# A change to a kernel

A Trainium2 kernel in raw Bass. Each change is traced through the code before it is run; then its result is given, and at the end why.

## The inputs

The reference program's inputs, by name, type and shape:

~~~text
x: float32 [3125, 128]
src: int32 [100000]
dst: int32 [100000]
L0_gnn_Wl0: float32 [128, 256]
L0_gnn_bl0: float32 [256]
L0_gnn_Wr0: float32 [128, 256]
L0_gnn_Wl1: float32 [256, 128]
L0_gnn_bl1: float32 [128]
L0_gnn_Wr1: float32 [256, 128]
L0_gnn_scale0: float32 []
L0_gnn_scale1: float32 []
L1_gnn_in_W: float32 [128, 128]
L1_gnn_in_b: float32 [128]
L1_gnn_dn_W: float32 [3, 128, 128]
L1_gnn_dn_b: float32 [3, 128]
L1_gnn_dn_g: float32 [3, 128]
L1_gnn_dn_beta: float32 [3, 128]
L1_gnn_pool_w: float32 [3, 128]
L1_gnn_bot_W: float32 [128, 128]
L1_gnn_bot_b: float32 [128]
L1_gnn_up_W: float32 [3, 256, 128]
L1_gnn_up_b: float32 [3, 128]
L1_gnn_up_g: float32 [3, 128]
L1_gnn_up_beta: float32 [3, 128]
L1_gnn_out_W: float32 [128, 128]
L1_gnn_out_b: float32 [128]
~~~

## The kernel

This version passes the check below. Parts that the changes do not touch are left out, as marked.

~~~python
from contextlib import ExitStack
import concourse.bass as bass
from concourse import mybir
ALU = mybir.AluOpType
ACT = mybir.ActivationFunctionType
AX = mybir.AxisListType
F32 = mybir.dt.float32
F16 = mybir.dt.float16
BF16 = mybir.dt.bfloat16
FP8 = mybir.dt.float8e4
I32 = mybir.dt.int32
U32 = mybir.dt.uint32
P = 128
NODES, FEAT, EDGES = 3125, 128, 100000
TILES = -(-NODES // P)
TAIL = NODES - (TILES - 1) * P
PAD = TILES * P
BLOCKS = 7
BLOCK = 448
COLS = BLOCKS * BLOCK
assert NODES <= COLS <= PAD
WIN = 8
# ... lines 23 to 35 left out
BATCH_PAIRS = BATCH // 2
# ... lines 37 to 40 left out
BLOCK_BATCHES = BLOCK // (BATCH * WIN)
FIRST_SUMS = 4
# ... lines 43 to 45 left out
CHECK_LAG = 4
FITS = 7
EP, EC = 125, 800
DMA = 16
# ... lines 50 to 65 left out
PACKINGS = 2
LEVEL_TILES = tuple(-(-n // P) for n in LAYOUT_NODES)
PITCH = (PAD,) + tuple(n + P for n in LAYOUT_NODES[1:])
COL_BLOCKS = (tuple((b * BLOCK, BLOCK) for b in range(BLOCKS)), ((0, 391), (391, 391), (782, 390), (1172, 390))) + (((0, 391), (391, 390)),) * 2
PASSES = (((0, 4), (4, 6), (6, BLOCKS)), ((0, 2), (2, 3), (3, 4)), ((0, 1), (1, 2)), ((0, 1), (1, 2)))
X_PARTS = ((4 * P, HALF, NODES), (3 * P, 8 * P, LEVEL_NODES[1]), (2 * P, LEVEL_NODES[2]))
MOST_DEGREE_ROOT = 20.0
assert MOST_DEGREE_ROOT ** 2 > SLOTS + 1
# ... lines 74 to 79 stand in the diff
    return [(t, min(3, tiles - t)) for t in range(0, tiles, 3)]
def gather_groups(level):
    return fours(LEVEL_TILES[level + 1])
def store_groups(level):
    return {13: [(0, 5), (5, 4), (9, 4)], 7: [(0, 4), (4, 3)]}[LEVEL_TILES[level + 1]]
def half_units(level):
    units = []
    for g, (m0, n) in enumerate(store_groups(level)):
# ... lines 88 to 99 left out
def before(counts, i):
    return sum(counts[:i])
# ... lines 102 to 111 left out
WHOLE_STEPS = (4096, 256, 16, 1)
INDEX_STEPS = WHOLE_STEPS[1:]
def score_keys(level):
    return [(2 * level + half, WHOLE_STEPS) for half in range(2)]
def tie_keys(level):
    return [k for lv in range(level - 1, -1, -1) for k in score_keys(lv)] + [(6, INDEX_STEPS)]
def gnn_kernel(nc, a, out):
    with ExitStack() as ctx:
        def sb(name, shape, dt):
            return ctx.enter_context(nc.sbuf_tensor(name, shape, dt))
        def sem(name):
            return ctx.enter_context(nc.semaphore(name))
        def dram(name, shape, dt):
            return nc.dram_tensor(name, shape, dt, kind="Internal").ap()
        edges = dram("edges", (EDGES,), I32)
        edge_table = dram("edge_table", (ROWS, SLOTS), I32)
        dk_dram = dram("dk_dram", (4, 2 * TILES, P), F32)
# ... lines 129 to 135 stand in the diff
        region1, region2 = region12[:, 0:6400], region12[:, 6400:12800]
        region34 = sb("region34", [P, 12800], F32)
        parts, region3 = region34[:, 0:6400], region34[:, 6400:12800]
# ... lines 139 to 151 left out
        slot_parts = sb("slot_parts", [P, 2, TILES], I32)
# ... lines 153 to 156 left out
        node_of = sb("node_of", [P, 3, LEVEL_TILES[1]], U32)
        d_up = sb("d_up", [P, PACKINGS, LEVEL_TILES[1]], F32)
# ... lines 159 to 172 left out
        keys = sb("keys", [P, 7, TILES], F32)
# ... lines 174 to 179 left out
        block_stats = keys[:, 0:2, :].rearrange("p k t -> p (k t)")[:, 0:6 * BLOCKS].rearrange("p (b k) -> p b k", k=6)
        flag = sb("flag", [P, 1], I32)
        tie = sb("tie", [P, 1], I32)
# ... lines 183 to 185 left out
        words = adj[:, :].bitcast(F32)
        gen_cols = words[:, 0:COLS]
        gen_hot = words[:, 3200:3200 + COLS // 2].bitcast(BF16)
        gen_rows = words[:, 4800:5056].bitcast(F16)
        gen_kept = words[:, 5100:8300].bitcast(F16).rearrange("p (t c) -> p t c", t=TILES)
        gen_degrees = words[:, 8300:8300 + PAD]
        gen_src = words[:, 11500:11501].bitcast(I32)
        gen_spare = words[:, 11504:11505]
        gen_all_src, gen_all_dst = (words[:, 12000 + EC * k:12000 + EC * (k + 1)].bitcast(I32) for k in range(2))
        gen_dst_f = words[:, 11502:11503]
        gen_nodes = words[:, 11510:11510 + TILES]
# ... lines 197 to 220 left out
        new_squares = region3[:, 5008:5008 + 3 * BLOCK].rearrange("p (r n) -> p r n", r=3)
# ... lines 222 to 230 left out
        dst_in, src_in, packed = (region1[0:EP, EC * k:EC * (k + 1)].bitcast(I32) for k in range(3))
        last_window, last_f = region1[0:EP, 3456:3456 + LASTS].bitcast(I32), region1[0:EP, 3488:3488 + LASTS]
# ... lines 233 to 235 left out
        edge_rows = region2[:, 3200:3200 + GROUPS * SLOTS].bitcast(I32).rearrange("p (g s) -> p g s", g=GROUPS)
# ... lines 237 to 244 left out
        excess_junk = region3[:, 5008:5008 + TILES * BATCH * WIN // 2].bitcast(FP8).rearrange("p (t n) -> p t n", t=TILES)
        adj_words = adj[:, :].bitcast(U32).rearrange("p (t n) -> p t n", t=TILES)
        def r34(at, words):
# ... lines 248 to 262 stand in the diff
        level_agg = {("in", 0): agg_t, ("dn", 0): agg_t, ("dn", 1): r34(1664, 1562), ("dn", 2): r34(3100, 781), ("bot", 3): r34(2100, 781),
                     ("up", 2): r34(3100, 781), ("up", 1): r34(1664, 1562), ("up", 0): r34(1664, COLS), ("out", 0): agg_t}
        level_squares = {("dn", 0): squares, ("dn", 1): r34(3354, 1562), ("dn", 2): r34(3881, 781),
                         ("up", 2): r34(3881, 781), ("up", 1): r34(3354, 1562), ("up", 0): r34(4800, COLS)}
        level_parts = [r34(at, n * P).bitcast(F16).rearrange("p (t k f) -> p t k f", t=n, k=2) for at, n in zip((0, 0, 0, 1100), LEVEL_TILES)]
        level_d = [d_all, r34(6618, 1562), r34(6618, 781), r34(6618, 781)]
        level_diag = [None] + [r34(at, n * P).rearrange("p (t n) -> p t n", t=n) for at, n in ((8180, 13), (7400, 7), (7400, 7))]
        up_diag = r34(11100, 13 * P).rearrange("p (t n) -> p t n", t=13)
# ... lines 271 to 277 stand in the diff
        abs_in = r34(11200, P).rearrange("p (s f) -> p s f", s=1)
        abs_up = r34(11200, 2 * P).rearrange("p (s f) -> p s f", s=2)
        psum = ctx.enter_context(nc.psum_tensor("psum", [P, 8, 512], F32))
# ... lines 281 to 348 left out
        totals_in = sem("totals_in")
        totals_out = sem("totals_out")
        hw_ready = sem("hw_ready")
# ... lines 352 to 361 stand in the diff
        final_ready = sem("final_ready")
        final_turned = sem("final_turned")
        w2_ready = sem("w2_ready")
        stored = sem("stored")
        more_consts = sem("more_consts")
        adj_stored = sem("adj_stored")
        node_rows_out = sem("node_rows_out")
        keys_ready = sem("keys_ready")
        nodes_stored = sem("nodes_stored")
        tile_counted = sem("tile_counted")
        counts_out = sem("counts_out")
        ranks_ready = sem("ranks_ready")
        picks_ready = sem("picks_ready")
# ... lines 375 to 380 stand in the diff
        dve_turn_done = sem("dve_turn_done")
        act_turned = sem("act_turned")
        dve_turned = sem("dve_turned")
# ... lines 384 to 421 left out
        C_TILES = [LEVEL_TILES[c[1] + (c[0] == "up" and c[1] < PACKINGS)] for c in CONVS]
# ... lines 423 to 425 left out
        X_ENDS = [tuple(COL_BLOCKS[0][b1 - 1][0] + BLOCK for _, b1 in PASSES[0]) if c[0] == "in" else () if c[0] == "out"
# ... lines 427 to 430 left out
        ups = [i for i, c in enumerate(CONVS) if c[0] == "up" and c[1] < PACKINGS]
        ACT_TURNS, DVE_TURNS = ([turn_counts(lv)[e][1] for lv in range(PACKINGS)] for e in range(2))
# ... lines 433 to 435 left out
        SKIP_GROUPS = [len((threes if lv == 0 else fours)(LEVEL_TILES[lv])) for lv in range(PACKINGS)]
# ... lines 437 to 443 left out
        SRC_GATHERS = [[n for _, n in store_groups(lv)] + [0] * 3 for lv in range(PACKINGS)]
        ROW_GATHERS = [[len(range(2 * g, min(2 * g + 2, LEVEL_TILES[lv + 1]))) for g in range(7)] for lv in range(PACKINGS)]
        HALF_STORES = [[len(half_parts(lv)) * ((len(store_groups(lv)) + 1 - k) // 2) for k in range(2)] for lv in range(PACKINGS)]
        def x_arrived(i, t):
            return before(C_X, i) + 1 + sum(end <= t * P for end in X_ENDS[i][:-1])
        def src_arrived(level, g):
            return DMA * sum(SRC_GATHERS[lv][g] for lv in range(level + 1))
        def rows_arrived(turn, g):
            return DMA * sum(ROW_GATHERS[k][g] for k in range(turn + 1))
        def half_saved(level, g):
            return DMA * (before([h[g % 2] for h in HALF_STORES], level) + len(half_parts(level)) * (g // 2 + 1))
        def src_block(level, m):
            at, words = gathered_src[level]
            return region12[:, at + m * words:at + (m + 1) * words]
        def dst_block(level, n):
# ... lines 459 to 465 stand in the diff
            return LEVEL_TILES[level] * 2 * (b1 - b0)
        def half_rows(level, g):
            words = store_groups(level)[g][1] * P // 4
            return r34(half_at[level][g % 2], LEVEL_TILES[level] * words).rearrange("p (d w) -> p d w", w=words)
        def turn_unit(level, u):
# ... lines 471 to 473 left out
            if u < len(halves):
                g, d0, count, at, n = halves[u]
                to = half_rows(level, g).bitcast(FP8)[:, d0:d0 + count, at * P:(at + n) * P]
                return e, k, bank, to, psum[:, bank, 0:count * n * P].rearrange("p (d n) -> p d n", d=count)
            n, g = full_units(level)[u - len(halves)]
            m0, count = gather_groups(level)[g]
            to = packed_adj[level + 1][:, m0:m0 + count, n * P:(n + 1) * P]
            return e, k, bank, to, psum[:, bank, 0:count * P].rearrange("p (d n) -> p d n", d=count)
# ... lines 482 to 499 left out
        def _(sp):
# ... lines 501 to 514 left out
            def store_tiles(t0, t1):
                sp.dma_start(out[t0 * P:t1 * P, :].rearrange("(t p) f -> p t f", p=P),
                             nodebuf[:, t0 * P:t1 * P].rearrange("p (t f) -> p t f", f=FEAT)).then_inc(stored, DMA)
# ... lines 518 to 525 stand in the diff
                sp.dma_start(dk_dram[0], dk_rows).then_inc(dk_out, DMA)
                sp.wait_ge(dk_out, DMA)
                row = dk_dram[0].rearrange("(v t) p -> v (t p)", v=2)
                sp.wait_ge(proj_done, 2 * TILES)
                sp.wait_ge(blocks_out, BLOCKS * FIRST_UNIT)
                sp.dma_start(d_all, row[0:1, 0:COLS].broadcast_to((P, COLS))).then_inc(db_in, DMA)
# ... lines 532 to 538 stand in the diff
                            last = max(u for u, unit in enumerate(units) if unit[0] == g and unit[1] < d1) + 1
                            sp.wait_ge(act_turned, before(ACT_TURNS, lv) + (last + 1) // 2)
                            sp.wait_ge(dve_turned, before(DVE_TURNS, lv) + last // 2)
                            sp.dma_start(half_table[lv].rearrange("(d p) w -> p d w", p=P)[:, d0:d1, m0 * P // 4:(m0 + n) * P // 4],
                                         half_rows(lv, g).bitcast(I32)[:, d0:d1, :]).then_inc(half_stored[g % 2], DMA)
                    if lv < PACKINGS - 1:
                        sp.wait_ge(act_turned, before(ACT_TURNS, lv + 1))
                        sp.wait_ge(dve_turned, before(DVE_TURNS, lv + 1))
                        sp.dma_start(adj_table[lv + 1].rearrange("(t p) w -> p t w", p=P), packed_adj[lv + 1].bitcast(I32)).then_inc(adj_stored, DMA)
# ... lines 548 to 588 left out
        def _(pool):
# ... lines 590 to 604 left out
            for n, step in enumerate(WHOLE_STEPS):
                pool.iota(steps_iota[:, n, :], pattern=[[step, FAN]], base=-sum(WHOLE_STEPS[:n]), channel_multiplier=0,
                          allow_small_or_imprecise_dtypes=True).then_inc(consts_ready, 1)
            pool.iota(keys[:, 6, :], pattern=[[-P, TILES]], base=4095, channel_multiplier=-1,
# ... lines 609 to 627 left out
            with pool.If(general < 1):
                def gather(to, table, rows, signal):
                    pool.indirect_dma_start(out=to, out_offset=None, in_=table,
                                            in_offset=bass.IndirectOffsetOnAxis(ap=rows, axis=0)).then_inc(signal, DMA)
                pool.wait_ge(node_rows_out, L_RAW[0])
                for lv in range(PACKINGS):
# ... lines 634 to 645 stand in the diff
                        gather(dst_block(lv, n).bitcast(I32), half_table[lv], node_of[:, lv, n:n + 1], rows_gathered[n // 2])
                for t, signal in enumerate(UP_SIGNALS):
                    if t == 0:
# ... lines 649 to 653 left out
                    gather(up_block(0, t).bitcast(I32), adj_table[0], node_of[:, 0, t:t + 1], up_gathered[signal])
# ... lines 655 to 708 left out
        def _(dve):
            steps = [0]
            def step(ins):
                ins.then_inc(dve_step, 1)
                steps[0] += 1
                dve.wait_ge(dve_step, steps[0])
            def rsqrt(to, of, half):
                v = nc.vector
                step(v.tensor_scalar(half.bitcast(I32), of.bitcast(I32), 1, None, ALU.logical_shift_right))
                step(v.tensor_scalar(to.bitcast(I32), half.bitcast(I32), -1.0, RSQRT_MAGIC, ALU.mult, ALU.add))
                for _ in range(3):
                    step(v.tensor_tensor(half, to, to, ALU.mult))
                    step(v.scalar_tensor_tensor(half, half, -0.5, of, ALU.mult, ALU.mult))
                    step(v.scalar_tensor_tensor(to, half, 1.5, to, ALU.add, ALU.mult))
# ... lines 723 to 728 left out
            def layernorm(src, to, junk, n):
# ... lines 730 to 738 left out
                return nc.vector.scalar_tensor_tensor(tiles(to), tiles(src), 0.0, per_node(inv), ALU.max, ALU.mult)
            def fit_powers(c0, c1, psum_cols):
# ... lines 741 to 743 left out
                step(nc.vector.tensor_scalar(bits.bitcast(I32), bits.bitcast(I32), 0x7F800000, None, ALU.bitwise_and))
                step(nc.vector.tensor_scalar(f.bitcast(I32), bits.bitcast(I32), -1.0, float(268 << 23), ALU.mult, ALU.add))
                step(nc.vector.tensor_scalar(u.bitcast(I32), f.bitcast(I32), -1.0, float(254 + 3 << 23), ALU.mult, ALU.add))
# ... lines 747 to 786 left out
            def edge_keys(g):
                dve.wait_ge(gathered[g], DMA)
                low, high, dest = (work[k].bitcast(I32) for k in range(3))
# ... lines 790 to 838 left out
            def general_degrees(level):
# ... lines 840 to 843 left out
                for b in range(BLOCKS):
                    nc.vector.tensor_copy(gen_degrees[:, b * BLOCK:(b + 1) * BLOCK], psum[:, b, 0:BLOCK]).then_inc(gen_degrees_back, 1)
# ... lines 846 to 865 left out
            def first_agg(to):
                return lambda b: nc.vector.tensor_scalar(to[:, b * BLOCK:(b + 1) * BLOCK], psum[:, b, 0:BLOCK],
                                                         1.0 / (UNIT_SCALE * COUNT), None, ALU.mult)
            def project(layer, width, bias, factor, to):
                for t in range(TILES):
# ... lines 871 to 874 left out
                    nc.vector.scalar_tensor_tensor(to[:, t, :], psum[:, t % 4, 0:width], factor[:, t:t + 1], tmp,
# ... lines 876 to 894 left out
            step(nc.vector.tensor_scalar(magnitude.bitcast(I32), vecs[:].bitcast(I32), 0x7FFFFFFF, None, ALU.bitwise_and))
# ... lines 896 to 904 left out
            nc.vector.tensor_scalar(abs_w.bitcast(I32), weights[:].bitcast(I32), 0x7FFFFFFF, None, ALU.bitwise_and).then_inc(abs_ready, 1)
# ... lines 906 to 930 left out
            def tanh(to, x, p, x2):
# ... lines 932 to 938 left out
                step(v.tensor_scalar(to, x2, TANH_Q[0], None, ALU.mult))
                for c in TANH_Q[1:-1]:
                    step(v.scalar_tensor_tensor(to, to, c, x2, ALU.add, ALU.mult))
                step(v.tensor_scalar(to, to, TANH_Q[-1], None, ALU.add))
                step(v.reciprocal(x2, to))
                step(v.tensor_tensor(to, p, x2, ALU.mult))
                step(v.tensor_scalar(to, to, BELOW_1, -BELOW_1, ALU.min, ALU.max))
                step(v.tensor_scalar(p, x, TANH_CLAMP, 1.0 - BELOW_1, ALU.is_ge, ALU.mult))
                step(v.tensor_tensor(to, to, p, ALU.add))
                step(v.tensor_scalar(p, x, -TANH_CLAMP, 1.0 - BELOW_1, ALU.is_le, ALU.mult))
                step(v.tensor_tensor(to, to, p, ALU.subtract))
            def second_layer(norm1):
# ... lines 951 to 953 left out
                for b0, b1 in ((0, 4), (4, BLOCKS)):
                    blocks_of(2, b0, b1, first_agg(agg1t[:, 1, :]))
                    for b in range(b0, b1):
                        dve.wait_ge(sq_ready, 2 * BLOCKS + b + 1)
                        block = agg_squares[:, b * BLOCK:(b + 1) * BLOCK]
# ... lines 959 to 1004 left out
            def first_layer():
# ... lines 1006 to 1016 left out
                step(v.tensor_copy(total, psum[:, 7, BLOCK:BLOCK + TILES]))
# ... lines 1018 to 1053 left out
            def layers(by_edges):
# ... lines 1055 to 1115 left out
                def choose(level):
# ... lines 1117 to 1123 left out
                    sign, bits = p.bitcast(I32), th.bitcast(I32)
# ... lines 1125 to 1127 left out
                    step(v.tensor_scalar(keys[:, 2 * level, :], sign, 32769.0, None, ALU.add))
                    step(v.tensor_scalar(sign, bits, 0xFFFF, None, ALU.bitwise_and))
                    step(v.tensor_scalar(keys[:, 2 * level + 1, :], sign, 1.0, None, ALU.add))
# ... lines 1131 to 1135 left out
                    def narrow(which, steps, step, total):
                        step(v.tensor_tensor(key, keys[:, which, :], equal, ALU.mult))
                        skipped = len(WHOLE_STEPS) - len(steps)
                        step(v.memset(base, 1.0 + sum(WHOLE_STEPS[:skipped])))
                        for n, size in enumerate(steps):
                            step(v.scalar_tensor_tensor(
                                compare_buf, key.rearrange("p (o t) -> p o t", o=1).broadcast_to((P, FAN, TILES)), base,
                                steps_iota[:, skipped + n, :].rearrange("p (j o) -> p j o", o=1).broadcast_to((P, FAN, TILES)),
                                ALU.subtract, ALU.is_ge))
                            total(v.tensor_reduce(search[:, 16:16 + FAN], compare_buf, AX.X, ALU.add))
                            step(v.tensor_scalar(search[:, 48:48 + FAN], psum[:, 7, 0:FAN], need, 0.0, ALU.is_ge, ALU.add, accum_out=count))
                            step(v.scalar_tensor_tensor(base, count, float(size), base, ALU.mult, ALU.add))
                        step(v.tensor_scalar(base, base, -float(sum(WHOLE_STEPS)), None, ALU.add))
                        step(v.tensor_scalar(above, key, base, 0.0, ALU.is_gt, ALU.add, accum_out=search[:, 16:17]))
                        total(v.tensor_scalar(equal, key, base, 0.0, ALU.is_equal, ALU.add, accum_out=search[:, 17:18]))
                        step(v.tensor_tensor(chosen, chosen, above, ALU.add))
                        step(v.tensor_tensor(need, need, psum[:, 7, 0:1], ALU.subtract))
# ... lines 1153 to 1156 left out
                    for which, steps in score_keys(level):
                        narrow(which, steps, step, total)
# ... lines 1159 to 1161 left out
                    with dve.If(tied > 0):
                        tie_counts = [0, 0]
                        def tie_link(ins):
# ... lines 1165 to 1167 left out
                        def tie_total(ins):
# ... lines 1169 to 1171 left out
                        for which, steps in tie_keys(level):
                            narrow(which, steps, tie_link, tie_total)
# ... lines 1174 to 1177 left out
                for i, (kind, level, slot, slots, norm) in enumerate(CONVS):
# ... lines 1179 to 1182 left out
                    if i in UNSCALED:
                        step(v.tensor_reduce(bounds[:, slot:slot + 1], nodes_t, AX.X, ALU.max, apply_absolute_value=True))
                        v.tensor_scalar(abs_w.bitcast(I32), weights[:].bitcast(I32), 0x7FFFFFFF, None, ALU.bitwise_and).then_inc(abs_ready, 1)
# ... lines 1186 to 1205 left out
                    blocks_of(unit, 0, BLOCKS, lambda b: v.scalar_tensor_tensor(
                        agg_t[:, b * BLOCK:(b + 1) * BLOCK], psum[:, b, 0:BLOCK], unfit[:, i:i + 1], d_all[:, b * BLOCK:(b + 1) * BLOCK],
# ... lines 1208 to 1221 left out
                    else:
# ... lines 1223 to 1227 left out
                        for c0, c1 in halves(level):
                            if level == 0:
                                v.tensor_scalar(agg_t[:, c0:c1], agg_t[:, c0:c1], minus_mean, None, ALU.add).then_inc(v_centered, 1)
                            else:
                                v.scalar_tensor_tensor(agg_t[:, c0:c1], agg_t[:, c0:c1], minus_mean, kept[:, c0:c1],
                                                       ALU.add, ALU.mult).then_inc(v_centered, 1)
                        normed = sum(c[4] is not None for c in CONVS[:i]) + 1
# ... lines 1235 to 1239 left out
                        for h, (c0, c1) in enumerate(halves(level)):
                            dve.wait_ge(relu_done, 2 * normed - 1 + h)
# ... lines 1242 to 1255 left out
            def unet():
# ... lines 1257 to 1266 left out
                def turn(level):
                    for u in range(1, turns(level), 2):
                        e, k, bank, to, source = turn_unit(level, u)
# ... lines 1270 to 1275 left out
                        v.tensor_copy(to, source, saturate=False).then_inc(dve_turned, 1)
                def pick(level):
# ... lines 1278 to 1280 left out
                    at = search_at[level]
                    compare = r34(at, FAN * tiles_here).rearrange("p (j t) -> p j t", j=FAN)
                    at += FAN * tiles_here
                    equal, key, above, chosen = (r34(at + k * tiles_here, tiles_here) for k in range(4))
# ... lines 1285 to 1290 left out
                    else:
                        dve.wait_ge(node_rows_out, before(L_RAW, level + 1))
                        step(v.tensor_scalar(x, node_rows[level][:, :, P], pool_norm[:, level:level + 1], None, ALU.mult))
                    tanh(th, x, p, x2)
                    step(v.tensor_scalar(th, th, 0.0, None, ALU.add))
                    sign, bits = p.bitcast(I32), th.bitcast(I32)
                    key_hi, key_lo = (node_rows[level][:, :, P + k] for k in range(2))
# ... lines 1298 to 1302 left out
                    step(v.tensor_scalar(key_lo, sign, 1.0, None, ALU.add))
                    if level == 0:
                        v.tensor_copy(node_rows[0][:, :, P + 3], dcol[:, 0, 0, :])
# ... lines 1306 to 1312 stand in the diff
                    step(v.tensor_copy(equal, kept))
                    step(v.memset(chosen, 0.0))
                    step(v.memset(need, float(LEVEL_NODES[level + 1])))
                    def narrow(source, steps, step, total):
                        step(v.tensor_tensor(key, source, equal, ALU.mult))
                        skipped = len(WHOLE_STEPS) - len(steps)
                        step(v.memset(base, 1.0 + sum(WHOLE_STEPS[:skipped])))
                        for n, size in enumerate(steps):
                            step(v.scalar_tensor_tensor(
                                compare, key.rearrange("p (o t) -> p o t", o=1).broadcast_to((P, FAN, tiles_here)), base,
                                steps_iota[:, skipped + n, :].rearrange("p (j o) -> p j o", o=1).broadcast_to((P, FAN, tiles_here)),
                                ALU.subtract, ALU.is_ge))
                            total(v.tensor_reduce(search[:, 16:16 + FAN], compare, AX.X, ALU.add))
                            step(v.tensor_scalar(search[:, 48:48 + FAN], psum[:, 7, 0:FAN], need, 0.0, ALU.is_ge, ALU.add, accum_out=count))
                            step(v.scalar_tensor_tensor(base, count, float(size), base, ALU.mult, ALU.add))
                        step(v.tensor_scalar(base, base, -float(sum(WHOLE_STEPS)), None, ALU.add))
                        step(v.tensor_scalar(above, key, base, 0.0, ALU.is_gt, ALU.add, accum_out=search[:, 16:17]))
                        total(v.tensor_scalar(equal, key, base, 0.0, ALU.is_equal, ALU.add, accum_out=search[:, 17:18]))
                        step(v.tensor_tensor(chosen, chosen, above, ALU.add))
                        step(v.tensor_tensor(need, need, psum[:, 7, 0:1], ALU.subtract))
# ... lines 1333 to 1342 left out
                    narrow(key_hi, WHOLE_STEPS, step, total)
                    narrow(key_lo, WHOLE_STEPS, step, total)
# ... lines 1345 to 1347 left out
                    with dve.If(tied > 0):
                        tie_counts = [0, 0]
                        def tie_link(ins):
# ... lines 1351 to 1353 left out
                        def tie_total(ins):
                            ins.then_inc(tie_in[level], 1)
                            tie_counts[1] += 1
                            dve.wait_ge(tie_out[level], tie_counts[1])
# ... lines 1358 to 1364 stand in the diff
                    v.tensor_copy(kept16[:, 0:tiles_here], chosen).then_inc(kept_ready, 1)
                    dve.wait_ge(kept_ready, level + 2)
                    if level == PACKINGS:
# ... lines 1368 to 1378 left out
                    picks = r34(picks_at[level], pairs * P).bitcast(BF16).rearrange("p (t n i) -> p t n i", n=P, i=2)
# ... lines 1380 to 1391 left out
                    v.tensor_tensor(node_of[:, level, 0:packed_tiles], above_tiles, psum[:, 6, packed_tiles:2 * packed_tiles], ALU.add
# ... lines 1393 to 1400 left out
                for lv in range(1, PACKINGS + 1):
# ... lines 1402 to 1416 left out
                def fit_first():
                    v.tensor_scalar(abs_in.bitcast(I32), weights[:, in_slot:in_slot + 1, :].bitcast(I32), 0x7FFFFFFF, None, ALU.bitwise_and
# ... lines 1419 to 1423 left out
                for i, (kind, level, slot, slots, norm) in enumerate(CONVS):
                    n_tiles = LEVEL_TILES[level]
                    x, agg = level_x[level], level_agg[kind, level]
                    d_row = late_d if kind in ("up", "out") and level == 0 else level_d[level]
                    if i in POOLED:
                        pick(level - 1)
                        if level <= PACKINGS:
                            turn(level - 1)
                        packed_degrees(level)
                    if i == 5:
                        step(v.tensor_reduce(bounds[:, slot:slot + 1], level_x[3][:, 0:LAYOUT_NODES[3]], AX.X, ALU.max, apply_absolute_value=True))
                        v.tensor_scalar(abs_up.bitcast(I32), weights[:, slot:slot + 2, :].bitcast(I32), 0x7FFFFFFF, None, ALU.bitwise_and).then_inc(abs_ready, 1)
# ... lines 1436 to 1439 left out
                    d_src = d_up[:, level, :] if i in ups else dcol[:, level, 0, :]
                    for t in range(n_src):
                        bank = 4 + t // 4 % 4
                        dve.wait_ge(hi_ready, before(C_TILES, i) + (t + 1 if i in POOLED else min(t - t % 4 + 4, n_src)))
                        source = packed_rows[level][:, t, 0:P] if i in POOLED else psum[:, bank, (t % 4) * P:(t % 4 + 1) * P]
# ... lines 1445 to 1451 stand in the diff
                        v.tensor_tensor(diag, ident[:].rearrange("p (o n) -> p o n", o=1).broadcast_to((P, n_tiles, P)), d_col,
                                        ALU.mult).then_inc(d_diag_ready, 1)
                        if i == 3:
# ... lines 1455 to 1523 left out
        def _(act):
# ... lines 1525 to 1566 left out
            adj_dests = adj[:, :].rearrange("p (t n) -> p t n", t=TILES)
# ... lines 1568 to 1574 left out
            def first_sums(b):
                act.wait_ge(sums0_done, b + 1)
                nc.scalar.activation(agg0t[:, b * BLOCK:(b + 1) * BLOCK], psum[:, 6 + b % 2, 0:BLOCK], ACT.Copy,
                                     scale=1.0 / (UNIT_SCALE * COUNT)).then_inc(sums0_out, 1)
            def sum_squares(b):
                c0, c1 = b * BLOCK, (b + 1) * BLOCK if b < BLOCKS - 1 else PAD
                act.wait_ge(sums0_out, b + 1)
                nc.scalar.activation(squares[:, c0:c1], agg0t[:, c0:c1], ACT.Square).then_inc(sq_ready, 1)
            for q in range(PAIRS):
# ... lines 1584 to 1587 left out
                b, at = divmod(q - 2 * BATCH_PAIRS * BLOCK_BATCHES - FIRST_SUMS, BATCH_PAIRS * BLOCK_BATCHES)
                if b >= 0 and at == 0:
                    first_sums(b)
                if b >= 0 and at == 1:
                    sum_squares(b)
                n, at = divmod(q + 1 - 2 * BATCH_PAIRS - CHECK_LAG, 2 * BATCH_PAIRS)
                if n >= 0 and at == 0:
# ... lines 1595 to 1665 left out
            with act.If(general < 1):
# ... lines 1667 to 1670 left out
                for b in range(2 * BLOCKS):
                    act.wait_ge(blocks_out, BLOCKS + b + 1)
                    m, c0 = b // BLOCKS, b % BLOCKS * BLOCK
                    if b >= BLOCKS + 3:
                        act.wait_ge(squares_added, b - BLOCKS - 2)
                    nc.scalar.activation(agg_squares[:, c0:c0 + BLOCK] if m == 0 else new_squares[:, b % BLOCKS % 3, :], agg1t[:, m, c0:c0 + BLOCK],
# ... lines 1677 to 1704 left out
                copy = lambda to, source, **k: nc.scalar.activation(to, source, ACT.Copy, **k)
# ... lines 1706 to 1715 left out
                def take_skip(p):
                    level, b0, b1, bank = SKIP_PASSES[p]
                    to = skip_stage if p < 2 else skip_total[level]
                    act.wait_ge(skip_summed, p + 1)
                    for b in range(b0, b1):
                        c0, width = COL_BLOCKS[level][b]
                        copy(to[:, c0:c0 + width], psum[:, bank + b - b0, 0:width], scale=unfit[:, SKIP_CONV[level]:SKIP_CONV[level] + 1]).then_inc(skip_out, 1)
                    if p == 2:
                        copy(skip_total[0][:, 0:4 * BLOCK], skip_stage).then_inc(skip_out, 1)
                normed = 0
                for i, (kind, level, slot, slots, norm) in enumerate(CONVS):
                    n_tiles = LEVEL_TILES[level]
                    x, agg = level_x[level], level_agg[kind, level]
                    if i in POOLED:
# ... lines 1730 to 1733 left out
                        for g, (t0, n) in enumerate((fours if below == 0 else threes)(LEVEL_TILES[below])):
                            act.wait_ge(hw_kept, before(L_RAW, below) + g + 1)
                            if below == 0:
                                copy(node_rows[0][:, t0:t0 + n, 0:P], psum[:, 3 + g % RAW_RING, 0:n * P].rearrange("p (t f) -> p t f", f=P)
                                     ).then_inc(node_rows_out, 1)
                            else:
                                copy(node_rows[below][:, t0:t0 + n, 0:P + 1], scored_group(below, g, n)).then_inc(node_rows_out, 1)
                        take_skip((0, 2, 3)[below])
                        for u in range(0, turns(below) if below < PACKINGS else 0, 2):
                            e, k, bank, to, source = turn_unit(below, u)
# ... lines 1744 to 1748 left out
                            if u < len(half_units(below)) and half_units(below)[u][0] >= 2:
                                g = half_units(below)[u][0]
                                act.wait_ge(half_stored[g % 2], half_saved(below, g - 2))
# ... lines 1752 to 1758 stand in the diff
                    d_src = d_up[:, level, :] if i in ups else dcol[:, level, 0, :]
                    for t in range(C_TILES[i]):
                        if i in POOLED:
                            source = packed_rows[level][:, t, 0:P]
# ... lines 1763 to 1776 left out
            with act.Else():
# ... lines 1778 to 1781 left out
                for i, (kind, level, slot, slots, norm) in enumerate(CONVS):
# ... lines 1783 to 1795 left out
                    if norm is not None:
                        normed += 1
                        for h, (c0, c1) in enumerate(halves(level)):
                            act.wait_ge(v_centered, 2 * normed - 1 + h)
# ... lines 1800 to 1804 left out
                        for h, (c0, c1) in enumerate(halves(level)):
                            nc.scalar.activation(nodes_t[:, c0:c1], agg_t[:, c0:c1], ACT.Relu, bias=vecs[:, beta:beta + 1],
                                                 scale=bn[:, 3:4]).then_inc(relu_done, 1)
# ... lines 1808 to 1817 left out
        def _(pe):
# ... lines 1819 to 1846 left out
            def first_sums(b, n0, n1):
# ... lines 1848 to 1851 left out
                for n in range(n0, n1):
                    t, k = n // 2, n % 2
                    last = pe.matmul(psum[:, 6 + b % 2, 0:BLOCK], parts0[:, t, k, :],
                                     adj[:, t * PAD + b * BLOCK:t * PAD + (b + 1) * BLOCK], start=(n == 0), stop=(n == 2 * TILES - 1))
                if n1 == 2 * TILES:
                    last.then_inc(sums0_done, 1)
            def sum_norms(t0, t1):
                pe.wait_ge(sq_ready, min(BLOCKS, -(-t1 * P // BLOCK)))
                for t in range(t0, t1):
                    last = pe.matmul(psum[:, 7, BLOCK + t:BLOCK + t + 1], squares[:, t * P:(t + 1) * P], ones[:, 0:1], start=True, stop=True)
# ... lines 1862 to 1866 left out
            for q in range(PAIRS):
# ... lines 1868 to 1872 left out
                for i in range(2):
# ... lines 1874 to 1877 left out
                    t, at = divmod(WIN * (2 * q + i), P)
                    loops = psum[:, q % BUILD_BANKS, i * KEYS:(i + 1) * KEYS].rearrange("p (j t) -> p j t", t=TILES)[:, :, t]
                    last = pe.matmul(loops, ident16[:], ident16[:, at:at + WIN], start=False, stop=True)
                last.then_inc(pair_done, 1)
                b, at = divmod(q - block_pairs - FIRST_SUMS, block_pairs)
                if b >= 0 and at < TILES:
                    first_sums(b, SUMS_PER_PAIR * at, SUMS_PER_PAIR * (at + 1))
                    sums = b * 2 * TILES + SUMS_PER_PAIR * (at + 1)
# ... lines 1886 to 1893 left out
            def general_sum(n, weight, rows):
                first = n * GEN_STEPS
                def products(lhs, k_rows, begin, end):
                    for k in range(len(lhs)):
                        for b in range(BLOCKS):
                            last = pe.matmul(psum[:, b, 0:BLOCK], lhs[k], gen_hot[0:k_rows, b * BLOCK:(b + 1) * BLOCK],
# ... lines 1900 to 1924 left out
            def fast_aggregate(unit, weight, ready, first, products=None, between=None):
                for half, (b0, b1) in enumerate(((0, 4), (4, BLOCKS))):
# ... lines 1927 to 1930 left out
                    for t in range(TILES):
# ... lines 1932 to 1935 left out
                        for k in range(2):
                            for b in range(b0, b1):
                                last = pe.matmul(psum[:, b, 0:BLOCK], weight(t, k),
                                                 adj[:, t * PAD + b * BLOCK:t * PAD + (b + 1) * BLOCK],
# ... lines 1940 to 1959 left out
            def degree_sums(level, by_edges):
# ... lines 1961 to 1975 left out
                else:
                    for d in range(TILES):
                        for t in range(TILES):
                            last = pe.matmul(psum[:, 7, d:d + 1], adj[:, t * PAD + d * P:t * PAD + (d + 1) * P], kept16[:, t:t + 1],
# ... lines 1980 to 2067 left out
            def layers(by_edges):
# ... lines 2069 to 2113 left out
                for i, (kind, level, slot, slots, norm) in enumerate(CONVS):
# ... lines 2115 to 2118 left out
                    else:
                        pe.wait_ge(xt_half, sum(c[4] is not None for c in CONVS[:i]))
# ... lines 2121 to 2159 left out
                    pe.wait_ge(weights_fit, len(CONVS) - len(UNSCALED) + sum(u <= i for u in UNSCALED))
# ... lines 2161 to 2204 left out
            def skip_sums(p, n0, n1):
                level, b0, b1, bank = SKIP_PASSES[p]
                blocks = b1 - b0
                for n in range(n0, n1):
# ... lines 2209 to 2213 left out
                    rows = adj[:, t * PAD + c0:t * PAD + c0 + width] if level == 0 else packed_adj[1][:, t, c0:c0 + width]
# ... lines 2215 to 2220 left out
            def pack(level, below, b_tiles, n_tiles, groups):
# ... lines 2222 to 2232 left out
                picks = r34(picks_at[below], -(-b_tiles // 2) * P).bitcast(BF16).rearrange("p (t n i) -> p t n i", n=P, i=2)
                for t in range(b_tiles):
                    last = pe.matmul(psum[:, 6, 0:2 * n_tiles].rearrange("p (k m) -> p k m", k=2), picks[:, t // 2, :, t % 2], found[:, t, :, 0:n_tiles],
# ... lines 2236 to 2243 left out
                def sum_degrees(n):
# ... lines 2245 to 2251 left out
                    for m in range(n_tiles):
                        last = pe.matmul(psum[:, 6, 64 + n:65 + n], packed_adj[level][:, m, n * P:(n + 1) * P],
                                         ones_col[:] if m < n_tiles - 1 else last_real[:, below:level],
                                         start=(m == 0), stop=(m == n_tiles - 1))
                    return last
                for u in range(turns(below)):
# ... lines 2258 to 2268 left out
                    if u < len(halves):
                        g, d0, count, m_at, n = halves[u]
                        m0 = store_groups(below)[g][0] + m_at
                        pe.wait_ge(src_gathered[g], src_arrived(below, g))
                        for d in range(d0, d0 + count):
                            for m in range(m0, m0 + n):
                                at = ((d - d0) * n + m - m0) * P
                                last = pe.matmul(psum[:, bank, at:at + P], src_block(below, m).bitcast(FP8)[:, d * P:(d + 1) * P], ident_h[:],
# ... lines 2277 to 2287 left out
                sum_degrees(n_tiles - 2)
                sum_degrees(n_tiles - 1).then_inc(packed_deg, 1)
# ... lines 2290 to 2298 left out
            def spin(count):
                for n in range(count):
                    pe.matmul(psum[:, 7, 32:32 + BLOCK], ident_h[:], adj[:, 0:BLOCK], start=True, stop=True)
            def unet():
# ... lines 2303 to 2305 left out
                for i, (kind, level, slot, slots, norm) in enumerate(CONVS):
                    n_tiles, here = LEVEL_TILES[level], level_parts[level]
                    groups = fours(n_tiles)
# ... lines 2309 to 2317 left out
                    if i in POOLED:
# ... lines 2319 to 2354 left out
                        if below == PACKINGS:
                            pe.wait_ge(skip_out, SKIP_OUT[3])
                            pe.wait_ge(node_rows_out, before(L_RAW, level))
                            for d in range(n_tiles):
                                for t in range(n_tiles):
                                    last = pe.matmul(psum[:, 6, 64 + d:65 + d], packed_adj[level][:, t, d * P:(d + 1) * P], kept16[:, t:t + 1],
                                                     start=(t == 0), stop=(t == n_tiles - 1))
                            last.then_inc(packed_deg, 1)
                        else:
                            pack(level, below, b_tiles, n_tiles, groups)
# ... lines 2365 to 2375 left out
                    def products(g):
# ... lines 2377 to 2381 left out
                        for t in range(t0, t0 + n):
                            at = psum[:, 4 + g % 4, (t - t0) * P:(t - t0 + 1) * P]
                            if kind == "up" and i not in ups:
                                pe.wait_ge(xt_ready, whole)
                                pe.matmul(at, level_x[level][:, t * P:(t + 1) * P], weights[:, slot + 1, :], start=True, stop=False)
                                last = pe.matmul(at, level_x[level + 1][:, t * P:(t + 1) * P], weights[:, slot, :], start=False, stop=True)
# ... lines 2388 to 2456 left out
~~~

## The check

Each version is built for the chip and then run in the instruction-level simulator with its race detector on. The run must end, and the outputs must be finite and agree with the reference within bounds. A version can fail by a data race, a semaphore race, a deadlock, NaN or inf, wrong values, a read of memory that it has not written, or a refusal by the build. The simulator fills memory that was never written with NaN and refuses most reads of bytes that still belong to an earlier tile.

## Change 1, to the kernel above

~~~diff
--- before.py
+++ after.py
@@ -74,6 +74,8 @@
 TURN_BANKS = 3
 ROW = (PAD, 13 * P, 7 * P, 4 * P)
 NODE_ROW = (P + 4, P + 6, P + 6)
+BOTH_ROW = 932
+assert BOTH_ROW >= PAD // 4 + NODE_ROW[0]
 def fours(tiles):
     return [(t, min(4, tiles - t)) for t in range(0, tiles, 4)]
 def threes(tiles):
@@ -129,7 +131,8 @@
         xs_dram = dram("xs_dram", (3, P, PAD), F32)
         adj_table = [dram(f"adj_table{lv}", (LEVEL_TILES[lv] * P, ROW[lv] // 4), I32) for lv in range(PACKINGS)]
         half_table = [dram(f"half_table{lv}", (LEVEL_TILES[lv] * P, ROW[lv + 1] // 4), I32) for lv in range(PACKINGS)]
-        node_table = [dram(f"node_table{lv}", (LEVEL_TILES[lv] * P, NODE_ROW[lv]), F32) for lv in range(PACKINGS)]
+        both_table = dram("both_table", (LEVEL_TILES[0] * P, BOTH_ROW), F32)
+        node_table = [None] + [dram(f"node_table{lv}", (LEVEL_TILES[lv] * P, NODE_ROW[lv]), F32) for lv in range(1, PACKINGS)]
         gen_table = {n: dram(f"gen_table{n}", (PAD, n), F16) for n in (256, 512)}
         adj = sb("adj", [P, TILES * PAD], FP8)
         region12 = sb("region12", [P, 12800], F32)
@@ -248,15 +251,17 @@
             return region34[:, at:at + words]
         def fp8_rows(at, words):
             return region12[:, at:at + words].bitcast(FP8)
-        gathered_src = [(0, 800), (0, 416), (0, 224)]
+        gathered_src = [(0, BOTH_ROW), (0, 416), (0, 224)]
         gathered_dst = [(0, 416), (2912, 224), (896, 128)]
         packed_adj = [None] + [fp8_rows(at, LEVEL_TILES[lv] * ROW[lv] // 4).rearrange("p (t n) -> p t n", n=ROW[lv])
                                for lv, at in ((1, 5408), (2, 10816))]
         packed_adj.append(packed_adj[2])
-        half_at = ((3828, 7828), (6618, 8282), (6618, 7514))
+        half_at = ((3808, 7808), (6618, 8282), (6618, 7514))
         node_rows = [r34(0, LEVEL_TILES[lv] * NODE_ROW[lv]).rearrange("p (t f) -> p t f", f=NODE_ROW[lv]) for lv in range(3)]
         packed_rows = [None] + [r34(at, LEVEL_TILES[lv] * NODE_ROW[lv - 1]).rearrange("p (t f) -> p t f", f=NODE_ROW[lv - 1])
-                                for lv, at in ((1, 11028), (2, 2100))] + [node_rows[2]]
+                                for lv, at in ((1, 1664), (2, 2100))] + [node_rows[2]]
+        gathered_rows = region12[:, 0:LEVEL_TILES[1] * BOTH_ROW].rearrange("p (t w) -> p t w", w=BOTH_ROW)[:, :, PAD // 4:PAD // 4 + NODE_ROW[0]]
+        packed_keys = keys[:, 2:6, 0:LEVEL_TILES[1]].rearrange("p k t -> p t k")
         search_at = (3328, 1768, 952)
         picks_at = (11028, 3100, 1100)
         level_x = [nodes_t, r34(4928, PITCH[1]), r34(8300, PITCH[2]), r34(3100, PITCH[3])]
@@ -271,7 +276,7 @@
         late_d = r34(9664, COLS)
         skip_raw = r34(9530, 13 * P)
         skip_parts = [ap.bitcast(F16).rearrange("p (t k f) -> p t k f", t=n, k=2) for ap, n in ((nodebuf[:], TILES), (r34(4928, 13 * P), 13))]
-        skip_stage = region12[:, 10816:10816 + 4 * BLOCK]
+        skip_stage = r34(11008, 4 * BLOCK)
         skip_total = [nodebuf[:, 0:COLS], r34(9530, LAYOUT_NODES[1])]
         up_block_at = ((2912, 3712, 4512, 10816, 11616, 0, 800, 1600, 5408, 6208, 7008, 7808, 8608), tuple(416 * m for m in range(7)))
         out_bias = r34(4800, P)
@@ -352,10 +357,9 @@
         hw_kept = sem("hw_kept")
         hi_ready = sem("hi_ready")
         lo_ready = sem("lo_ready")
-        v_centered = sem("v_centered")
+        v_centered = both_stored = sem("v_centered_or_both_stored")
         v_squared = sem("v_squared")
         coef_ready = sem("coef_ready")
-        relu_done = sem("relu_done")
         xs_out = sem("xs_out")
         weights_fit = sem("weights_fit")
         xs_in = sem("xs_in")
@@ -375,6 +379,7 @@
         nodes_found = sem("nodes_found")
         nodes_known = sem("nodes_known")
         nodes_gathered = sem("nodes_gathered")
+        rows_moved = relu_done = sem("rows_moved_or_relu_done")
         rows_gathered = [sem(f"rows_gathered{n}") for n in range(len(SUMS))]
         src_gathered, up_gathered = rows_gathered[7:10], rows_gathered[10:16]
         act_turn_done = sem("act_turn_done")
@@ -459,7 +464,7 @@
             at, words = gathered_dst[level]
             return region12[:, at + n * words:at + (n + 1) * words]
         def up_block(level, t):
-            at, words = up_block_at[level][t], gathered_src[level][1]
+            at, words = up_block_at[level][t], ROW[level] // 4
             return region12[:, at:at + words]
         def skip_sizes(p):
             level, b0, b1, bank = SKIP_PASSES[p]
@@ -518,8 +523,10 @@
             def store_tail():
                 sp.dma_start(out[whole:NODES, :], nodebuf[0:TAIL, whole:PAD]).then_inc(stored, DMA)
             with sp.If(general < 1):
-                sp.dma_start(adj_table[0].rearrange("(t p) w -> p t w", p=P),
-                             adj[:, :].bitcast(I32).rearrange("p (t w) -> p t w", t=TILES)).then_inc(adj_stored, DMA)
+                adj_rows = adj[:, :].bitcast(I32).rearrange("p (t w) -> p t w", t=TILES)
+                both_rows = both_table.rearrange("(t p) w -> p t w", p=P)
+                sp.dma_start(both_rows[:, :, 0:PAD // 4].bitcast(I32), adj_rows).then_inc(both_stored, DMA)
+                sp.dma_start(adj_table[0].rearrange("(t p) w -> p t w", p=P), adj_rows).then_inc(adj_stored, DMA)
                 sp.wait_ge(centered, 3)
                 sp.dma_start(xs_dram[0], nodebuf[:]).then_inc(xs_out, DMA)
                 sp.wait_ge(dkrows_ready, 1)
@@ -532,7 +539,8 @@
                 for lv in range(PACKINGS):
                     sp.wait_ge(node_rows_out, before(L_RAW, lv + 1))
                     sp.wait_ge(keys_ready, lv + 1)
-                    sp.dma_start(node_table[lv].rearrange("(t p) f -> p t f", p=P), node_rows[lv]).then_inc(nodes_stored, DMA)
+                    to = both_rows[:, :, PAD // 4:PAD // 4 + NODE_ROW[0]] if lv == 0 else node_table[lv].rearrange("(t p) f -> p t f", p=P)
+                    sp.dma_start(to, node_rows[lv]).then_inc(nodes_stored, DMA)
                     units = half_units(lv)
                     for g, (m0, n) in enumerate(store_groups(lv)):
                         for d0, d1 in half_parts(lv):
@@ -634,12 +642,25 @@
                     tiles_up = LEVEL_TILES[lv + 1]
                     pool.wait_ge(nodes_known, lv + 1)
                     pool.wait_ge(adj_stored, DMA * (lv + 1))
+                    if lv == 0:
+                        pool.wait_ge(both_stored, DMA)
+                        pool.wait_ge(nodes_stored, DMA)
                     for g, (m0, n) in enumerate(store_groups(lv)):
                         for m in range(m0, m0 + n):
-                            gather(src_block(lv, m).bitcast(I32), adj_table[lv], node_of[:, lv, m:m + 1], src_gathered[g])
-                    pool.wait_ge(nodes_stored, DMA * (lv + 1))
-                    for m in range(tiles_up):
-                        gather(packed_rows[lv + 1][:, m, :], node_table[lv], node_of[:, lv, m:m + 1], nodes_gathered)
+                            if lv == 0:
+                                gather(src_block(0, m), both_table, node_of[:, 0, m:m + 1], src_gathered[g])
+                            else:
+                                gather(src_block(lv, m).bitcast(I32), adj_table[lv], node_of[:, lv, m:m + 1], src_gathered[g])
+                    if lv == 0:
+                        for g in range(len(store_groups(0))):
+                            pool.wait_ge(src_gathered[g], src_arrived(0, g))
+                        pool.tensor_copy(packed_rows[1][:, :, 0:P], gathered_rows[:, :, 0:P]).then_inc(rows_moved, 1)
+                        pool.tensor_copy(packed_keys, gathered_rows[:, :, P:P + 4]).then_inc(rows_moved, 1)
+                        pool.wait_ge(rows_moved, 2)
+                    else:
+                        pool.wait_ge(nodes_stored, DMA * (lv + 1))
+                        for m in range(tiles_up):
+                            gather(packed_rows[lv + 1][:, m, :], node_table[lv], node_of[:, lv, m:m + 1], nodes_gathered)
                     for g in range(len(store_groups(lv))):
                         pool.wait_ge(half_stored[g % 2], half_saved(lv, g))
                     for n in range(tiles_up):
@@ -1306,7 +1327,7 @@
                         v.tensor_copy(node_rows[0][:, :, P + 2], keys[:, 6, :]).then_inc(keys_ready, 1)
                     elif level == 1:
                         v.tensor_copy(node_rows[1][:, :, P + 5], dcol[:, 1, 0, 0:tiles_here])
-                        v.tensor_copy(node_rows[1][:, :, P + 2:P + 5], packed_rows[1][:, :, P:P + 3]).then_inc(keys_ready, 1)
+                        v.tensor_copy(node_rows[1][:, :, P + 2:P + 5], packed_keys[:, :, 0:3]).then_inc(keys_ready, 1)
                     else:
                         dve.sem_inc(keys_ready, 1)
                     base, need, count = search[:, 0:1], search[:, 1:2], search[:, 2:3]
@@ -1358,7 +1379,7 @@
                         if level == 0:
                             narrow(keys[:, 6, :], INDEX_STEPS, tie_link, tie_total)
                         for column in range((0, 3, 5)[level]):
-                            narrow(packed_rows[level][:, :, P + column], INDEX_STEPS if column == (0, 2, 4)[level] else WHOLE_STEPS, tie_link, tie_total)
+                            narrow(packed_keys[:, :, column] if level == 1 else packed_rows[level][:, :, P + column], INDEX_STEPS if column == (0, 2, 4)[level] else WHOLE_STEPS, tie_link, tie_total)
                     step(v.tensor_tensor(chosen, chosen, equal, ALU.add))
                     if level == PACKINGS:
                         step(v.tensor_copy(dcol[:, level + 1, 1, 0:tiles_here], chosen))
@@ -1445,7 +1466,7 @@
                         v.scalar_tensor_tensor(level_parts[level][:, t, 1, :], source, d_src[:, t:t + 1], level_parts[level][:, t, 0, :],
                                                ALU.mult, ALU.subtract).then_inc(lo_ready, 1)
                     if i in POOLED and level <= PACKINGS:
-                        step(v.tensor_copy(d_up[:, level - 1, 0:n_tiles], packed_rows[level][:, :, P + (3 if level == 1 else 5)]))
+                        step(v.tensor_copy(d_up[:, level - 1, 0:n_tiles], packed_keys[:, :, 3] if level == 1 else packed_rows[level][:, :, P + 5]))
                     if level > 0:
                         d_col = dcol[:, level, 0, 0:n_tiles].rearrange("p (t o) -> p t o", o=1).broadcast_to((P, n_tiles, P))
                         diag = up_diag if kind == "up" and level == 1 else level_diag[level]
@@ -1752,7 +1773,7 @@
                             act.wait_ge(act_turn_done, k + 1)
                             copy(to, source, saturate=False).then_inc(act_turned, 1)
                         if below < PACKINGS:
-                            act.wait_ge(nodes_gathered, DMA * sum(LEVEL_TILES[1:level + 1]))
+                            act.wait_ge(*((rows_moved, 2) if level == 1 else (nodes_gathered, DMA * LEVEL_TILES[2])))
                         else:
                             act.wait_ge(node_rows_out, before(L_RAW, level))
                         act.wait_ge(packed_d, level)
~~~

### Trace

1. Hunks in order.
 - `BOTH_ROW = 932`, with an assert against 800 + 132.
 - `both_table` in DRAM replaces `node_table[0]`.
 - `gathered_src[0]` goes from 800 to 932 words, `half_at[0]` from (3828, 7828) to (3808, 7808), and `packed_rows[1]` from 11028 to 1664. New views are `gathered_rows` (region12) and `packed_keys` (`keys[:, 2:6, 0:13]`).
 - `skip_stage` moves from region12 10816 to region34 11008.
 - `v_centered`/`both_stored` share a semaphore, as do `rows_moved`/`relu_done`.
 - `up_block` takes `ROW[level] // 4`.
 - SP stores adjacency twice and sends level 0 node rows to `both_table`.
 - Pool at level 0 gathers joint rows, then makes two `tensor_copy` moves.
 - DVE reads `packed_keys` in three places.
 - ACT waits `rows_moved` 2 or `nodes_gathered` 16·7.

2. Row width. PAD = 25·128 = 3200, so PAD//4 = 800, and 800 + 132 = 932: the assert holds with equality. Thirteen blocks take 13·932 = 12116 words of region12's 12800, and block 12 spans 11184..12116. PE reads `src_block(below, m).bitcast(FP8)[:, d * P:(d + 1) * P]` with d up to 24, ending at byte 3200, before the node words. `up_block` keeps 800 words for level 0 and 416 for level 1, which fits its offsets.

3. Does the wider gather land on live region12 bytes? `packed_adj[1]` is 5408..10816 and is written by full units, after the dst gathers. Those are issued after `pool.wait_ge(half_stored[g % 2], half_saved(lv, g))` and after `pool.wait_ge(rows_moved, 2)`. So half-unit reads and both Pool moves are finished before dst blocks 0..5408 or packed rows replace the source rows. Old `skip_stage` (10816..12608) is what had to leave; it did.

4. Are the DRAM bytes there before the gather? Pool waits `both_stored` 16 and `nodes_stored` 16, the full increment of one DMA each. The Trainium skill's DMA page says only the full 16 means all data landed. SP stores disjoint columns 0:800 and 800:932. The node store depends on `node_rows_out` and `keys_ready`, neither of which needs a gather, so moving its wait earlier makes no cycle.

5. Pool moves. The loop waits `src_arrived(0, g)` = 80, 64, 64 for groups 5, 4, 4, on `rows_gathered[7:10]`; dst gathers use indices 0..6. Operands are SBUF F32 on both sides, which is legal for Pool. The second copy does not read what the first wrote, and the wait for 2 covers both.

6. `packed_rows[1]` now spans 1664..3380. Old bytes there: `node_rows[0]` 0..3300, read by SP's store, closed by the `nodes_stored` wait; and the search compare from 3328, closed because `node_of` follows the search and the gather follows `node_of`. Next owner: `level_agg["dn", 1]` at 1664..3226. It is filled from sums over all parts, hence after every hi and lo read of `packed_rows[1][:, t, 0:P]`. The key columns survive in `keys`, which is why the later tie and `d_up` reads were redirected.

7. `packed_keys`: four columns hold hi, lo, index and degree factor (P..P+3). `narrow` uses 0..2 and `d_up` uses 3. `keys[:, 6]` and `block_stats` in `keys[:, 0:2]` are untouched. DVE's readers come after `hi_ready`, which ACT raises after `rows_moved` 2. Other aliases of rows 2..5 on the fast path are not printed.

8. Semaphore sharing. The printed `v_centered` and `relu_done` uses stand in the general path (`layers`, `act.Else()`); `both_stored` and `rows_moved` stand under `general < 1`. Printed uses are exclusive. `nodes_gathered` now counts only level 2's seven gathers, 112, which matches the ACT wait.

9. `half_at[0]`: buffer 0 needs 25·5·32 = 4000 words, 3808..7808; buffer 1 needs 25·4·32 = 3200, 7808..11008. With FAN = 16 (as the 4096/256/16 steps suggest) `chosen` is at 3328 + 400 + 75 = 3803..3828, so halves now overwrite its columns 5..24. The half write follows the gather, which follows `node_of`. `kept16` copies `chosen` earlier, so the printed reads precede it; DVE reads after `node_of` are not printed.

10. `skip_stage` at region34 11008..12800. Who else owns it? `picks_at[0]` = 11028 and its view has 13 pairs · 128 = 1664 words: 11028..12692, written by DVE near the end of `pick(0)` and read by PE in `pack`. Nearly all of `skip_stage` lies over it. In region12 it did not.

11. Question: is `take_skip(0)` after PE has read the picks? ACT calls `take_skip((0, 2, 3)[below])` right after the `node_rows` copies and before any turn; its wait is `skip_summed` ≥ 1 from PE. So the order rests on where PE runs `skip_sums(0, ...)`, in left-out lines. One printed clue: for the same call at below 2, `pe.wait_ge(skip_out, SKIP_OUT[3])` stands ahead of the last matmuls of pooling, where there are no gathers to wait for. Those sums therefore go beside the selection. If pass 0 is placed likewise, it completes during `pick(0)`'s search.

12. Following that placement: ACT writes `skip_stage` while DVE is still searching, then DVE writes picks at 11028 on. No printed DVE line waits for `skip_out` before picks, and ACT's `act.wait_ge(skip_summed, p + 1)` carries no news of picks. Two engines write the same words unordered, and the stage must live until `copy(skip_total[0][:, 0:4 * BLOCK], skip_stage)` at pass 2, so picks would also spoil it. A placement of pass 0 after `pack`'s picks matmul would order it.

13. Other neighbours of the stage: `skip_raw` (9530..11194) and `skip_total[1]` (to about 11092) overlap its first words. `skip_total[1]` is written by ACT in pass 3, after the pass 2 copy. The writer of `skip_raw` is not printed.

14. Weighing. Gathers, moves, counts and semaphores close on printed lines. The riskiest access is ACT's write of `skip_stage` over level 0's picks; no printed line closes it, and the printed pattern points to an unordered pair. The forecast is a data race between ACT's stage write and DVE's picks write, with damaged skip values behind it. A pass remains possible if pass 0 sits after the picks are read.

Verdict before the run: it fails with a data race (chance of passing: 42 in 100).

### Result

The version passed the check. It also gave the right result on a Trainium2 chip.

## Why change 1 passed

A near version produced NaN or inf:

~~~text
NonfiniteError: both_table has 1536 nan elements, 1.2711864406779663% of the runs that the gather moves
~~~

From that version to this one:

~~~diff
--- before.py
+++ after.py
@@ -75,5 +75,5 @@
 ROW = (PAD, 13 * P, 7 * P, 4 * P)
 NODE_ROW = (P + 4, P + 6, P + 6)
-BOTH_ROW = 944
+BOTH_ROW = 932
 assert BOTH_ROW >= PAD // 4 + NODE_ROW[0]
 def fours(tiles):
~~~

The easiest place to break is the whole-row gather `gather(src_block(0, m), both_table, ...)`: it moves all `BOTH_ROW` words of a row, so every one needs a writer.

Two stores fill a row. `both_rows[:, :, 0:PAD // 4]` covers words 0 to 799, and `both_rows[:, :, PAD // 4:PAD // 4 + NODE_ROW[0]]` covers 800 to 931. With `BOTH_ROW = 932` those are the whole row, and `pool.wait_ge(both_stored, DMA)` with `pool.wait_ge(nodes_stored, DMA)` puts both stores before the gather. The Trainium skill's DMA page says the full 16 means the data has landed.

The near version differs only in `BOTH_ROW = 944`. Twelve words per row then have no writer. Over one gather of 128 rows that is 12·128 = 1536 elements, and 12/944 is 1.2711864%, both as the message prints. The assert uses `>=`, so it accepts 944 and does not protect; the equal width does.

The rule comes from the check: never-written memory holds NaN, and the message shows that moving it is reported. The printed consumers take words 0 to 799 and 800 to 931 only, so on a chip the padding would likely do no harm (not run).

The trace in hindsight. Step 10's overlap of the stage with the picks is real; steps 11 and 12 went wrong, step 11 first. It took the branch `if below == PACKINGS:`, where `pe.wait_ge(skip_out, SKIP_OUT[3])` stands, as a sign of where pass 0 runs. That branch does no packing, so it cannot place pass 0 against `pack`. Step 12 then treated this inference as evidence of an unordered pair, and step 14 built its forecast of a data race on it.

The printed layout pointed the other way. The earlier `packed_rows[1]` also began at 11028, on `picks_at[0]`, and passed because its gather waits for `nodes_known`. The new `skip_stage` takes over that vacated stretch, and `half_at[0]` moved down 20 words so that 7808 + 3200 ends exactly at 11008. That suggests, without proving, a stage filled after the picks are read; the clean race-detector run supports it.

Step 2 saw the assert hold with equality but did not ask what a larger width would do. Step 4 named columns 0:800 and 800:932 without concluding that they fill the row. Step 13 omitted `abs_in` and `abs_up` at 11200 and `up_diag` at 11100, which lie inside the stage, and `late_d` (9664 to 12800), which covers it.

To carry over. When two tables are merged so that one gather moves whole rows, add up the columns each store writes and compare the sum with the row width: padding that nobody reads later is still moved, and the check reports it.
